# A change to a kernel

A Trainium2 kernel in raw Bass. Each change is traced through the code before it is run; then its result is given, and at the end why.

## The inputs

From the reference program:

~~~python
kernel_name = 'mk_seq_postln_d4_jaxref_r8_5e3ff8'
~~~

The reference program's inputs, by name, type and shape:

~~~text
L0_attn_hidden_states: float32 [1, 1024, 512]
L0_attn_up_w: float32 [128, 512]
L0_attn_gate_w: float32 [128, 512]
L0_attn_local_point: float32 [128]
L0_attn_local_approx_output: float32 [512, 128]
L0_attn_fuse_weight: float32 [512, 128, 6]
L0_attn_discount_factor: float32 [6]
L0_attn_ffn_gate_w: float32 [1248, 512]
L0_attn_ffn_up_w: float32 [1248, 512]
L0_attn_ffn_down_w: float32 [512, 1248]
L0_ffn_W_org: float32 [512, 512]
L0_ffn_lora_down: float32 [8, 512, 64]
L0_ffn_lora_up: float32 [8, 64, 512]
L0_ffn_lora_keys: float32 [8, 128]
L0_ffn_Wq: float32 [128, 512]
L1_attn_weight_qkv: float32 [6144, 512]
L1_attn_weight_proj: float32 [512, 4096]
L1_ffn_gate_w: int32 [512, 1792]
L1_ffn_gate_z: int32 [4, 1792]
L1_ffn_gate_s: float32 [4, 1792]
L1_ffn_up_w: int32 [512, 1792]
L1_ffn_up_z: int32 [4, 1792]
L1_ffn_up_s: float32 [4, 1792]
L1_ffn_down_w: int32 [1792, 512]
L1_ffn_down_z: int32 [14, 512]
L1_ffn_down_s: float32 [14, 512]
L2_attn_Win: float32 [64, 512]
L2_attn_bin: float32 [64]
L2_attn_ln1_w: float32 [4, 64]
L2_attn_ln1_b: float32 [4, 64]
L2_attn_phz_re: float32 [4, 64]
L2_attn_phz_im: float32 [4, 64]
L2_attn_lc_re: float32 [4, 64]
L2_attn_lc_im: float32 [4, 64]
L2_attn_sc_lin: float32 [4, 64]
L2_attn_ln2_w: float32 [4, 64]
L2_attn_ln2_b: float32 [4, 64]
L2_attn_W1: float32 [4, 256, 64]
L2_attn_b1: float32 [4, 256]
L2_attn_W2: float32 [4, 64, 256]
L2_attn_b2: float32 [4, 64]
L2_attn_lnl_w: float32 [64]
L2_attn_lnl_b: float32 [64]
L2_attn_Wout: float32 [512, 64]
L2_attn_bout: float32 [512]
L2_ffn_W_base: float32 [512, 512]
L2_ffn_b_base: float32 [512]
L2_ffn_A: float32 [64, 512]
L2_ffn_B: float32 [512, 64]
L2_ffn_WL: float32 [64, 512]
L2_ffn_WR: float32 [512, 64]
L3_attn_wq_w: float32 [512, 512]
L3_attn_wq_b: float32 [512]
L3_attn_wk_w: float32 [16, 512]
L3_attn_wk_b: float32 [16]
L3_attn_wv_w: float32 [16, 512]
L3_attn_wv_b: float32 [16]
L3_attn_wo_w: float32 [512, 512]
L3_attn_wo_b: float32 [512]
L3_ffn_w_gate: int32 [1376, 512]
L3_ffn_w_up: int32 [1376, 512]
L3_ffn_w_down: int32 [512, 1376]
L3_ffn_scale_gate: float32 []
L3_ffn_scale_up: float32 []
L3_ffn_scale_down: float32 []
~~~

## The kernel

This version passes the check below. Parts that the changes do not touch are left out, as marked.

~~~python
from contextlib import ExitStack
import numpy as np
import concourse.bass as bass
from concourse import mybir
F32 = mybir.dt.float32
F32R = mybir.dt.float32r
BF16 = mybir.dt.bfloat16
I32 = mybir.dt.int32
ALU = mybir.AluOpType
ACT = mybir.ActivationFunctionType
AX = mybir.AxisListType
P = 128
TOK = 1024
DIM = 512
NT = TOK // P
KC = DIM // P
HALF = 512
EPS = 1e-5
FFN_COUNTERS = ("x_hi", "x_lo", "w_hi", "w_lo", "gate_done", "up_done", "gated", "product", "wd_hi", "wd_lo",
                "h_hi", "h_lo", "h_used", "dequantised")
class Chip:
    def __init__(self, nc, ctx):
        self.nc, self.ctx = nc, ctx
        self.x_tok = self.sb("x_tok", [P, NT, DIM], F32)
        self.x_feat = self.sb("x_feat", [P, KC, TOK], F32)
        self.ident = self.sb("ident", [P, P], F32)
        self.stats = self.sb("ln_stats", [P, NT, 6], F32)
        self.mean_var = self.sb("ln_mean_var", [P, NT, 2], F32)
# ... lines 29 to 36 left out
        psum = ctx.enter_context(nc.psum_tensor("psum", [P, 8, 512], F32))
        self.bank = [psum[:, i, :] for i in range(8)]
    def sb(self, name, shape, dt, ctx=None):
        return (ctx or self.ctx).enter_context(self.nc.sbuf_tensor(name, shape, dt))
    def sem(self, name):
        return self.ctx.enter_context(self.nc.semaphore(name))
class Tail:
    NAMES = ("out_ready", "out_taken", "ln_step", "var_ready", "std_ready", "normed", "transposed", "feat_ready")
    def __init__(self, chip, out_bank, tr_bank, last=False):
        self.c, self.out_bank, self.tr_bank, self.last = chip, out_bank, tr_bank, last
        (self.out_ready, self.out_taken, self.ln_step, self.var_ready, self.std_ready, self.normed,
         self.transposed, self.feat_ready) = chip.tail_sems
        self.base = NT * chip.tails
        chip.tails += 1
# ... lines 51 to 53 left out
        def step(ins):
            c.ln_count += 1
            ins.then_inc(self.ln_step, 1)
            dve.wait_ge(self.ln_step, c.ln_count)
# ... lines 58 to 71 left out
    def act_std(self, act, t):
        c, nc = self.c, self.c.nc
        act.wait_ge(self.var_ready, self.base + t + 1)
        nc.scalar.activation(c.std[:, t:t + 1], c.mean_var[:, t, 1:2], ACT.Sqrt,
                             bias=c.eps[:, 0:1]).then_inc(self.std_ready, 1)
    def act_copy(self, act, t):
        c, nc = self.c, self.c.nc
        act.wait_ge(self.transposed, self.base + t + 1)
        src = self.tr_bank[t % 2][:, :].rearrange("p (k n) -> p k n", k=KC)
        nc.scalar.copy(c.x_feat[:, :, t * P:(t + 1) * P], src).then_inc(self.feat_ready, 1)
    def act(self, act):
        for t in range(NT):
            self.act_std(act, t)
            if t and not self.last:
                self.act_copy(act, t - 1)
        if not self.last:
            self.act_copy(act, NT - 1)
            act.wait_ge(self.feat_ready, self.base + NT)
    def pe(self, pe, t):
        c, nc = self.c, self.c.nc
        if self.last:
            return
        pe.wait_ge(self.normed, self.base + t + 1)
        if t + self.base >= 2:
            pe.wait_ge(self.feat_ready, self.base + t - 1)
        for k in range(KC):
            ins = nc.tensor.transpose(self.tr_bank[t % 2][:, k * P:(k + 1) * P],
                                      c.x_tok[:, t, k * P:(k + 1) * P], c.ident[:, :])
        ins.then_inc(self.transposed, 1)
def each_tile(eng, tiles, body):
    body(0, 0, True)
    body(1, 1, True)
    if tiles >= 4:
        with eng.Fori(1, tiles // 2) as i:
            body(2 * i, 0, False)
            body(2 * i + 1, 1, False)
    if tiles % 2:
        body(tiles - 1, 0, False)
def setup(c):
# ... lines 111 to 113 left out
    with nc.Block() as block:
        @block.gpsimd
        def _(pool):
            nc.gpsimd.memset(c.eps[:, :], EPS)
            nc.gpsimd.memset(c.ident[:, :], 0.0).then_inc(zeroed, 1)
            pool.wait_ge(zeroed, 1)
            nc.gpsimd.affine_select(out=c.ident[:, :], in_=c.ident[:, :], compare_op=ALU.not_equal, fill=1.0,
                                    base=0, pattern=[[-1, P]], channel_multiplier=1).then_inc(ready, 1)
            pool.wait_ge(ready, 1)
PASSES = ((0, 0), (0, 1), (1, 0))
class FfnFront:
    UP = 2 * KC * P
    def __init__(self, c, name, weights, zeros=None, scales=None, scale=None, down_too=True):
        self.c, self.scope, self.name = c, ExitStack(), name
        self.weights, self.zeros, self.scales, self.scale = weights, zeros, scales, scale
# ... lines 129 to 140 left out
    def load_tile(self, sp, f, slot):
        sp.dma_start(self.raw[:, slot, :], self.weights[f]).then_inc(self.loaded[slot], 16)
    def load_zeros_scales(self, sp, f):
        sp.dma_start(self.z_int[:, :], self.zeros[f].partition_broadcast(P)).then_inc(self.zs_loaded, 16)
        sp.dma_start(self.s_all[:, :], self.scales[f].partition_broadcast(P)).then_inc(self.zs_loaded, 16)
    def load_first(self, sp):
        self.load_tile(sp, 0, 0)
        if self.zeros is not None:
            self.load_zeros_scales(sp, 0)
        if self.scale is not None:
            for i, one in enumerate(self.scale):
                sp.dma_start(self.sc[:, i:i + 1], one.partition_broadcast(P)).then_inc(self.scale_loaded, 16)
        self.load_tile(sp, 1, 1)
def swiglu(c, front, down=None, last=None, x_loaded=None, first_loads=None, extra_loads=None,
# ... lines 155 to 161 left out
    with ExitStack() as own:
        def sb(n, shape, dt, scope=own):
            return c.sb(f"{name}_{n}", shape, dt, scope)
        def sem(n):
            return c.sem(f"{name}_{n}")
# ... lines 167 to 208 left out
        def split_w_down(engine, g, part):
            for f in groups[g]:
                if part == 0:
                    nc.scalar.copy(wd[:, 0, f, :], w_down[:, f, :]).then_inc(wd_hi, 1)
                else:
                    engine.wait_ge(wd_hi, base["wd_hi"] + f + 1)
                    nc.vector.tensor_tensor(wd[:, 1, f, :], w_down[:, f, :], wd[:, 0, f, :].bitcast(F32),
                                            ALU.subtract).then_inc(wd_lo, 1)
        with nc.Block() as block:
            if table is not None:
                @block.gpsimd
                def _(pool):
                    pool.wait_ge(x_lo, base["x_lo"] + 2)
                    table.pool(pool, lambda pool, f: pool.wait_ge(product, base["product"] + 2 * f + 2))
# ... lines 223 to 227 left out
                def load(f, slot, first):
                    if not first:
                        sp.wait_ge(w_lo, base["w_lo"] + f - 1)
                        front.load_tile(sp, f, slot)
                    if zeros is not None and not (first and slot == 0):
                        sp.wait_ge(zs_used, f)
                        front.load_zeros_scales(sp, f)
                    if first and slot == 1 and extra_loads is not None:
                        extra_loads(sp)
                    if first and slot == 1 and not quantised:
                        sp.dma_start(w_down[:, :, :], down).then_inc(down_loaded, 16)
# ... lines 239 to 303 left out
            def _(act):
                def split_x(half):
                    cols = slice(half * HALF, (half + 1) * HALF)
                    if x_loaded is not None:
                        act.wait_ge(x_loaded[half], 16)
                    nc.scalar.copy(x[:, 0, :, cols], c.x_feat[:, :, cols]).then_inc(x_hi, 1)
                def split_w_up(f, slot, first):
                    if quantised:
                        act.wait_ge(dequantised, base["dequantised"] + f + 1)
                    else:
                        act.wait_ge(loaded[slot], base["loaded"][slot] + 8 * (f - slot) + 16)
                    if not first:
                        act.wait_ge(up_done, base["up_done"] + 2 * f - 2)
                    nc.scalar.copy(w_up[:, slot, 0, :], stage[:, slot, 0:up_width]).then_inc(w_hi, 1)
                def silu(f, fresh=False):
                    for half in range(2):
                        act.wait_ge(gate_done, base["gate_done"] + 2 * f + half + 1)
                        if not (fresh and half == 0):
                            act.wait_ge(product, base["product"] + 2 * f + half)
                        nc.scalar.activation(gate[:, :], g_bank[half][:, :], ACT.Silu).then_inc(gated, 1)
                def tile(f, slot, first):
                    silu(f, first and slot == 0)
                    split_w_up(f + 2, slot, False)
                split_x(0)
                split_w_up(0, 0, True)
                split_x(1)
                split_w_up(1, 1, True)
                if extra_act is not None:
                    extra_act(act)
# ... lines 333 to 356 left out
            def _(dve):
                if scale is not None:
                    dve.wait_ge(scale_loaded, 16 * len(scale))
                def split_x(half):
                    dve.wait_ge(x_hi, base["x_hi"] + half + 1)
                    cols = slice(half * HALF, (half + 1) * HALF)
                    nc.vector.tensor_tensor(x[:, 1, :, cols], c.x_feat[:, :, cols], x[:, 0, :, cols].bitcast(F32),
                                            ALU.subtract).then_inc(x_lo, 1)
# ... lines 365 to 389 left out
                def multiply(f):
                    for half in range(2):
                        dve.wait_ge(gated, base["gated"] + 2 * f + half + 1)
                        dve.wait_ge(up_done, base["up_done"] + 2 * f + half + 1)
                        nc.vector.tensor_tensor(hidden[:, f, half * HALF:(half + 1) * HALF], gate[:, :],
                                                u_bank[half][:, :], ALU.mult).then_inc(product, 1)
                def tile(f, slot, first):
                    multiply(f)
                    split_w_up(f + 2, slot, False)
                split_w_up(0, 0, True)
                split_x(1)
                split_w_up(1, 1, True)
                if extra_dve is not None:
                    extra_dve(dve)
# ... lines 404 to 410 left out
                for t in range(NT):
# ... lines 412 to 414 left out
                    if t + 2 < NT:
                        split_h(dve, t + 2, 0, 1)
    for counter, times in (("x_hi", 2), ("x_lo", 2), ("w_hi", tiles), ("w_lo", tiles), ("gate_done", 2 * tiles),
                           ("up_done", 2 * tiles), ("gated", 2 * tiles), ("product", 2 * tiles),
                           ("wd_hi", tiles), ("wd_lo", tiles), ("h_hi", 2 * NT), ("h_lo", 2 * NT),
                           ("h_used", NT), ("dequantised", tiles if quantised else 0)):
        base[counter] += times
    for slot in range(2):
        base["loaded"][slot] += 16 * len(range(slot, tiles, 2))
def gradient_ffn(c, a):
    nc = c.nc
    G, GRAD_ORDER_MIN, THD = 6, 4, 2.5
    with ExitStack() as own:
        def sb(n, shape):
            return c.sb(f"series_{n}", shape, F32, own)
# ... lines 430 to 441 left out
        def stream(sp):
            sp.dma_start(w_proj[:, :, :, :], a["L0_proj"]).then_inc(proj_loaded, 16)
            for half in range(2):
                cols = slice(half * HALF, (half + 1) * HALF)
                sp.dma_start(c.x_feat[:, :, cols], a["x_feat"].rearrange("(k p) n -> p k n", p=P)[:, :, cols])\
                    .then_inc(x_loaded[half], 16)
        def loads(sp):
            sp.dma_start(point[:, :], a["L0_point"]).then_inc(small_loaded, 16)
            sp.dma_start(disc[:, :], a["L0_disc"].partition_broadcast(P)).then_inc(small_loaded, 16)
            sp.dma_start(w_fuse[:, :, :], a["L0_fuse"]).then_inc(fuse_loaded, 16)
            sp.dma_start(c.x_tok[:, :, :], a["x_tok"].rearrange("(t p) n -> p t n", p=P)).then_inc(tok_loaded, 16)
        def project(pe):
            pe.wait_ge(proj_loaded, 16)
            for half in range(2):
                pe.wait_ge(x_loaded[half], 16)
                for which in range(2):
                    for k in range(KC):
                        ins = nc.tensor.matmul(c.bank[4 + 2 * which + half][:, :], w_proj[:, which, k, :],
                                               c.x_feat[:, k, half * HALF:(half + 1) * HALF],
                                               start=k == 0, stop=k == KC - 1)
            ins.then_inc(projected, 1)
        def series(pe, t, bank):
            if t == 0:
                pe.wait_ge(fuse_loaded, 16)
                pe.wait_ge(step, G + 5)
            for m in range(G + 1):
                nc.tensor.matmul(bank[:, :], terms[:, m, t * P:(t + 1) * P], w_fuse[:, m, :],
                                 start=m == 0, stop=False)
        def ratios(act):
            act.wait_ge(diff_ready, 2)
            nc.scalar.activation(ratio[:, :], diff[:, :], ACT.Exp).then_inc(ratio_ready, 1)
        def make_terms(dve):
            count = 0
            def then(ins):
                nonlocal count
                count += 1
                ins.then_inc(step, 1)
                dve.wait_ge(step, count)
# ... lines 480 to 501 left out
def product_tiles(c, pe, tail, w, t, chunks=KC):
    nc = c.nc
    if t + tail.base >= 2:
        pe.wait_ge(tail.out_taken, tail.base + t - 1)
    for k in range(chunks):
        ins = nc.tensor.matmul(tail.out_bank[t % 2][:, :], c.x_feat[:, k, t * P:(t + 1) * P], w[:, k, :],
                               start=k == 0, stop=k == chunks - 1)
    ins.then_inc(tail.out_ready, 1)
def lora_then_single_key(c, a, load_ahead):
    nc = c.nc
    E, R, K = 8, 64, P
    RC = E * R // P
    KV, PER, SLOTS = 8, 4, 3
    with ExitStack() as own:
        def sb(n, shape):
            return c.sb(f"lora_{n}", shape, F32, own)
        def sem(n):
            return c.sem(f"lora_{n}")
# ... lines 520 to 536 left out
        COEFF_STEP = 6
        with nc.Block() as block:
            @block.sync
            def _(sp):
# ... lines 541 to 543 left out
                sp.dma_start(down[:, :, :], a["L0_lora_down"]).then_inc(w_loaded, 16)
                c.rot.load(sp, a)
                for g in range(KV):
                    if g >= SLOTS:
# ... lines 548 to 555 left out
            def _(pool):
                nc.gpsimd.memset(ones[:, :], 1.0).then_inc(ones_ready, 1)
            @block.tensor
            def _(pe):
# ... lines 560 to 565 left out
                pe.wait_ge(wide_ready, 1)
                nc.tensor.matmul(c.bank[1][:, 0:E], q_wide[:, :], keys[:, :], start=True, stop=True)\
                    .then_inc(scores_ready, 1)
                pe.wait_ge(w_loaded, 32)
# ... lines 570 to 599 left out
            def _(act):
# ... lines 601 to 612 left out
                tail.act(act)
                c.rot.act(act)
                tail_values.act(act)
            @block.vector
            def _(dve):
                count = 0
                def then(ins):
                    nonlocal count
                    count += 1
                    ins.then_inc(step, 1)
                    dve.wait_ge(step, count)
# ... lines 624 to 643 left out
                def add_heads(g):
                    dve.wait_ge(wo_loaded[g % SLOTS], 16 * (g // SLOTS + 1))
                    if g:
                        dve.wait_ge(summed, g)
                    nc.vector.tensor_tensor(pair[:, :, :], wo[:, g % SLOTS, 0:2, :], wo[:, g % SLOTS, 2:4, :],
                                            ALU.add).then_inc(paired, 1)
                    dve.wait_ge(paired, g + 1)
                    nc.vector.tensor_tensor(wo_sum[:, g, :], pair[:, 0, :], pair[:, 1, :], ALU.add)\
                        .then_inc(summed, 1)
# ... lines 653 to 664 left out
                add_heads(7)
                c.rot.dve(dve)
                for i in range(KC):
                    dve.wait_ge(merged, i + 1)
# ... lines 669 to 672 left out
    def __init__(self, c, own):
        self.base, self.bias = c.sb("two_base", [P, KC, DIM], F32, own), c.sb("two_bias", [P, DIM], F32, own)
        self.low, self.high = c.sb("two_low", [64, 2, DIM], F32, own), c.sb("two_high", [64, 2, DIM], F32, own)
        self.loaded, self.base_loaded = c.sem("two_loaded"), c.sem("two_base_loaded")
    def load(self, sp, a):
        sp.dma_start(self.low[:, :, :], a["L2_low"]).then_inc(self.loaded, 16)
        sp.dma_start(self.high[:, :, :], a["L2_high"]).then_inc(self.loaded, 16)
        sp.dma_start(self.base[:, :, :], a["L2_base"]).then_inc(self.base_loaded, 16)
        sp.dma_start(self.bias[:, :], a["L2_bias"].partition_broadcast(P)).then_inc(self.base_loaded, 16)
def two_loras(c, weights):
    nc = c.nc
    R, SCALING = 64, 16 / 64
    with ExitStack() as own:
        def sb(n, shape):
            return c.sb(f"two_{n}", shape, F32, own)
        def sem(n):
            return c.sem(f"two_{n}")
# ... lines 690 to 695 left out
        with nc.Block() as block:
            @block.tensor
            def _(pe):
                pe.wait_ge(summed, 2)
                for i in range(KC):
                    nc.tensor.matmul(c.bank[i][:, :], low_sum[:, i * P:(i + 1) * P], high_sum[:, :],
                                     start=True, stop=True).then_inc(delta_ready, 1)
                pe.wait_ge(eff_ready, KC)
                for t in range(NT):
                    product_tiles(c, pe, tail, w_eff, t)
                    if t:
                        tail.pe(pe, t - 1)
                tail.pe(pe, NT - 1)
            @block.scalar
            def _(act):
                tail.act(act)
            @block.vector
            def _(dve):
                dve.wait_ge(loaded, 32)
                for pair, total in ((low, low_sum), (high, high_sum)):
                    nc.vector.tensor_tensor(total[:, :], pair[:, 0, :], pair[:, 1, :], ALU.add).then_inc(summed, 1)
                dve.wait_ge(base_loaded, 32)
                for i in range(KC):
                    dve.wait_ge(delta_ready, i + 1)
                    nc.vector.scalar_tensor_tensor(w_eff[:, i, :], c.bank[i][:, :], SCALING, base[:, i, :],
                                                   ALU.mult, ALU.add).then_inc(eff_ready, 1)
                for t in range(NT):
                    tail.dve(dve, t, bias)
C_DIM, C_DEPTH, C_FF = 64, 4, 256
class Rotation:
    LEVELS = 10
    def __init__(self, c):
        self.c = c
        self.wave = c.sb("wave", [P, C_DEPTH, TOK], F32)
        self.decay = c.sb("decay", [P, C_DEPTH], F32)
        self.start = c.sb("scan_start", [P, C_DEPTH], F32)
        self.half_ready = c.sem("rot_done")
        self.other, self.tmp = (c.x_feat[:, 2 * i:2 * i + 2, :].rearrange("p a (b n) -> p (a b) n", b=2)
                                for i in range(2))
        self.par = c.sb("rot_par", [P, 4, C_DEPTH], F32)
        self.turn = c.sb("rot_turn", [P, self.LEVELS, 2, C_DEPTH], F32)
        self.small = c.sb("rot_small", [P, 8, C_DEPTH], F32)
        self.sign = c.sb("rot_sign", [P, 1], F32)
        self.loaded, self.step = c.sem("rot_loaded"), c.sem("rot_step")
        self.size_ready, self.root_ready = c.sem("rot_size"), c.sem("rot_root")
        self.decay_ready = c.sem("rot_decay")
        self.turns_ready, self.turn_step = c.sem("rot_turns"), c.sem("rot_turn_step")
    def load(self, sp, a):
        sp.dma_start(self.par[:, :, :], a["L2_par"]).then_inc(self.loaded, 16)
    def act(self, act):
        nc, small = self.c.nc, self.small
        act.wait_ge(self.size_ready, 1)
        nc.scalar.activation(small[:, 5, :], small[:, 4, :], ACT.Sqrt).then_inc(self.root_ready, 1)
        act.wait_ge(self.size_ready, 2)
        nc.scalar.activation(self.decay[:, :], small[:, 6, :], ACT.Tanh).then_inc(self.decay_ready, 1)
    def dve(self, dve):
        nc, small, par = self.c.nc, self.small, self.par
        count = 0
        def then(ins):
            nonlocal count
            count += 1
            ins.then_inc(self.turn_step, 1)
            dve.wait_ge(self.turn_step, count)
        tt, ts, stt = nc.vector.tensor_tensor, nc.vector.tensor_scalar, nc.vector.scalar_tensor_tensor
        big, zero, re, im, size, root, length = (small[:, i, :] for i in range(7))
        dve.wait_ge(self.loaded, 16)
        then(stt(re, par[:, 0, :], -1.0, par[:, 0, :], ALU.mult, ALU.max))
        then(stt(im, par[:, 1, :], -1.0, par[:, 1, :], ALU.mult, ALU.max))
        then(tt(big, re, im, ALU.max))
        then(ts(zero, big, 0.0, None, ALU.is_equal))
        then(tt(length, big, zero, ALU.add))
        then(nc.vector.reciprocal(size, length))
        then(tt(re, par[:, 0, :], size, ALU.mult))
        then(tt(im, par[:, 1, :], size, ALU.mult))
        then(tt(re, re, zero, ALU.add))
        then(tt(size, re, re, ALU.mult))
        then(tt(root, im, im, ALU.mult))
        tt(size, size, root, ALU.add).then_inc(self.size_ready, 1)
        dve.wait_ge(self.root_ready, 1)
        then(tt(length, big, root, ALU.mult))
        nc.vector.tensor_copy(length, length).then_inc(self.size_ready, 1)
        then(nc.vector.reciprocal(size, root))
        then(tt(re, re, size, ALU.mult))
        then(tt(im, im, size, ALU.mult))
        then(tt(size, re, re, ALU.mult))
        then(tt(root, im, im, ALU.mult))
        then(tt(size, size, root, ALU.add))
        then(ts(size, size, -0.5, 1.5, ALU.mult, ALU.add))
        turn = self.turn
        then(tt(turn[:, 0, 0, :], re, size, ALU.mult))
        then(tt(turn[:, 0, 1, :], im, size, ALU.mult))
        for n in range(1, self.LEVELS):
            cos, sin = turn[:, n - 1, 0, :], turn[:, n - 1, 1, :]
            then(tt(re, cos, cos, ALU.mult))
            then(tt(im, sin, sin, ALU.mult))
            then(tt(turn[:, n, 0, :], re, im, ALU.subtract))
            then(stt(turn[:, n, 1, :], cos, 2.0, sin, ALU.mult, ALU.mult))
        nc.vector.tensor_copy(re, re).then_inc(self.turns_ready, 1)
    def pool(self, pool, after_tile):
        nc, wave, other, tmp = self.c.nc, self.wave, self.other, self.tmp
        in_one_tile = {7: 3, 8: 2, 9: 1}
        count = 0
        def then(ins):
            nonlocal count
            count += 1
            ins.then_inc(self.step, 1)
            pool.wait_ge(self.step, count)
        mul = nc.gpsimd.tensor_tensor
        for half, (re, im, sign) in enumerate(((1.0, 0.0, 1.0), (0.0, 1.0, -1.0))):
            rows = slice(half * C_DIM, (half + 1) * C_DIM)
            nc.gpsimd.memset(wave[rows, :, 0:1], re)
            nc.gpsimd.memset(other[rows, :, 0:1], im)
            then(nc.gpsimd.memset(self.sign[rows, :], sign))
        pool.wait_ge(self.turns_ready, 1)
        tile = 0
        for level in range(self.LEVELS):
            n, ops = 1 << level, 0
            def paced(ins):
                nonlocal ops, tile
                then(ins)
                ops += 1
                if level in in_one_tile and ops % in_one_tile[level] == 0:
                    after_tile(pool, tile)
                    tile += 1
            cos, sin = (self.turn[:, level, i, :].unsqueeze(2).to_broadcast([P, C_DEPTH, n]) for i in range(2))
            src, dst = slice(0, n), slice(n, 2 * n)
            paced(mul(tmp[:, :, src], other[:, :, src], sin, ALU.mult))
            paced(mul(wave[:, :, dst], wave[:, :, src], cos, ALU.mult))
            paced(mul(wave[:, :, dst], wave[:, :, dst], tmp[:, :, src], ALU.subtract))
            if level < self.LEVELS - 1:
                paced(mul(tmp[:, :, src], wave[:, :, src], sin, ALU.mult))
                paced(mul(other[:, :, dst], other[:, :, src], cos, ALU.mult))
                paced(mul(other[:, :, dst], other[:, :, dst], tmp[:, :, src], ALU.add))
        pool.wait_ge(self.loaded, 16)
        then(mul(tmp[:, :, 0], self.par[:, 2, :], wave[:, :, 1], ALU.mult))
        then(mul(tmp[:, :, 1], self.par[:, 3, :], other[:, :, 1], ALU.mult))
        then(mul(tmp[:, :, 0], tmp[:, :, 0], tmp[:, :, 1], ALU.subtract))
        nc.gpsimd.tensor_scalar(self.start[:, :], tmp[:, :, 0], self.sign[:, 0:1], None, ALU.mult)\
            .then_inc(self.half_ready, 1)
def conv_stack(c, a, load_ahead):
    nc, rot = c.nc, c.rot
    FT = C_FF // P
    LOW = C_DIM
    ONE = 96
    with ExitStack() as own:
        def sb(n, shape):
            return c.sb(f"conv_{n}", shape, F32, own)
        def sem(n):
            return c.sem(f"conv_{n}")
        packed = sb("packed", [P, KC * LOW + C_DEPTH * FT * LOW + 4 * C_DEPTH + 2])
        w_in = packed[:, 0:KC * LOW].rearrange("p (k d) -> p k d", k=KC)
        at = KC * LOW + C_DEPTH * FT * LOW
        w2 = packed[:, KC * LOW:at].rearrange("p (i f d) -> p i f d", i=C_DEPTH, f=FT)
        cols = packed[:, at:at + 4 * C_DEPTH].rearrange("p (i n) -> p i n", i=C_DEPTH)
        last_cols = packed[0:LOW, at + 4 * C_DEPTH:]
        high = sb("high", [ONE + 1, C_DEPTH * C_FF + DIM])
        w1_all = high[:, 0:C_DEPTH * C_FF].rearrange("p (i f) -> p i f", i=C_DEPTH)
        w_out = high[:, C_DEPTH * C_FF:]
        w1 = sb("w1", [ONE + 1, C_FF])
        col = sb("col", [P, 4])
        rows = sb("rows", [P, 2 * C_DEPTH + 1, LOW])
        fold = sb("fold", [P, LOW])
        fold_sc = sb("fold_sc", [P, C_DEPTH, LOW])
        h, centred, square = sb("h", [P, NT, LOW]), sb("centred", [P, NT, LOW]), sb("square", [P, NT, LOW])
        twice = sb("twice", [P, NT, 2, LOW])
        total, mean, var, rstd = sb("total", [P, NT]), sb("mean", [P, NT]), sb("var", [P, NT]), sb("rstd", [P, NT])
        power = sb("power", [P, NT])
        y, turned, state, back = sb("y", [P, TOK]), sb("turned", [P, TOK]), sb("state", [P, TOK]), sb("back", [P, TOK])
        normed2, hidden = sb("normed2", [ONE + 1, TOK]), sb("hidden", [P, FT, TOK])
        tail = Tail(c, c.bank[4:6], c.bank[6:8])
        tr_bank, half_bank, ff_bank = c.bank[0:2], (c.bank[2], c.bank[7]), c.bank[3:7]
        HT = NT // 2
        in_loaded, loaded, const = sem("in_loaded"), sem("loaded"), sem("const")
        step, h_in = sem("step"), sem("h_in")
        var_ready, rstd_ready = sem("var_ready"), sem("rstd_ready")
        normed, turned_up, y_ready = sem("normed"), sem("transposed"), sem("y_ready")
        back_ready, conv_ready = sem("back_ready"), sem("conv_ready")
        w1_ready, ff_ready, hidden_ready, mlp_ready = sem("w1_ready"), sem("ff_ready"), sem("hidden"), sem("mlp")
        n2_ready, col_ready = sem("n2_ready"), sem("col_ready")
        LOADS = 16 * 3
        with nc.Block() as block:
            @block.sync
            def _(sp):
                sp.dma_start(packed[:, 0:KC * LOW], a["C_packed"][:, 0:KC * LOW]).then_inc(in_loaded, 16)
                sp.dma_start(rows[:, :, :], a["C_rows"].partition_broadcast(P)).then_inc(loaded, 16)
                sp.dma_start(packed[:, KC * LOW:], a["C_packed"][:, KC * LOW:]).then_inc(loaded, 16)
                sp.dma_start(high[:, :], a["C_high"]).then_inc(loaded, 16)
                load_ahead(sp)
            @block.gpsimd
            def _(pool):
                nc.gpsimd.memset(power[:, :], -0.5).then_inc(const, 1)
                pool.wait_ge(const, 1)
                nc.gpsimd.memset(normed2[LOW:ONE + 1, :], 0.0).then_inc(const, 1)
                pool.wait_ge(const, 2)
                nc.gpsimd.memset(fold[:, :], 0.0).then_inc(const, 1)
                pool.wait_ge(const, 3)
                nc.gpsimd.memset(normed2[ONE:ONE + 1, :], 1.0).then_inc(const, 1)
                pool.wait_ge(const, 4)
                nc.gpsimd.affine_select(out=fold[:, :], in_=fold[:, :], compare_op=ALU.not_equal, fill=1.0,
                                        base=0, pattern=[[-1, LOW]], channel_multiplier=1).then_inc(const, 1)
                pool.wait_ge(const, 5)
                nc.gpsimd.affine_select(out=fold[:, :], in_=fold[:, :], compare_op=ALU.not_equal, fill=1.0,
                                        base=-LOW, pattern=[[-1, LOW]], channel_multiplier=1).then_inc(const, 1)
                pool.wait_ge(const, 6)
                pool.wait_ge(loaded, LOADS)
                for i in range(C_DEPTH):
                    ins = nc.gpsimd.tensor_tensor(fold_sc[:, i, :], fold[:, :], rows[:, C_DEPTH + i, :], ALU.mult)
                ins.then_inc(const, 1)
                def root(n):
                    for half in range(2):
                        tiles = slice(half * HT, (half + 1) * HT)
                        pool.wait_ge(var_ready, 2 * n + half + 1)
                        nc.gpsimd.tensor_tensor(rstd[:, tiles], var[:, tiles], power[:, tiles], ALU.pow)\
                            .then_inc(rstd_ready, 1)
                def prepare(i, first):
                    if not first:
                        pool.wait_ge(ff_ready, 4 * i)
                    nc.gpsimd.tensor_copy(w1[:, :], w1_all[:, i, :]).then_inc(w1_ready, 1)
                    if not first:
                        pool.wait_ge(hidden_ready, 4 * i)
                    nc.gpsimd.tensor_copy(col[:, :], cols[:, i, :]).then_inc(col_ready, 1)
                    root(2 * i)
                    root(2 * i + 1)
                prepare(0, True)
                with pool.Fori(1, C_DEPTH) as i:
                    prepare(i, False)
                root(2 * C_DEPTH)
            @block.tensor
            def _(pe):
                pe.wait_ge(in_loaded, 16)
                for t in range(NT):
                    for k in range(KC):
                        ins = nc.tensor.matmul(half_bank[t // HT][:, t % HT * LOW:(t % HT + 1) * LOW],
                                               c.x_feat[:, k, t * P:(t + 1) * P], w_in[:, k, :],
                                               start=k == 0, stop=k == KC - 1)
                ins.then_inc(h_in, 1)
                def transposes(n):
                    for half in range(2):
                        pe.wait_ge(normed, 2 * n + half + 1)
                        for t in range(NT // 2):
                            ins = nc.tensor.transpose(tr_bank[half][:, t * P:(t + 1) * P],
                                                      twice[:, half * NT // 2 + t, :, :]
                                                      .rearrange("p a d -> p (a d)"), c.ident[:, :])
                        ins.then_inc(turned_up, 1)
                def layer(i):
                    transposes(2 * i)
                    for half in range(2):
                        pe.wait_ge(back_ready, 2 * i + half + 1)
                        for t in range(half * NT // 2, (half + 1) * NT // 2):
                            ins = nc.tensor.matmul(half_bank[half][:, t % HT * LOW:(t % HT + 1) * LOW],
                                                   back[:, t * P:(t + 1) * P], fold_sc[:, i, :],
                                                   start=True, stop=True)
                        ins.then_inc(conv_ready, 1)
                    transposes(2 * i + 1)
                    pe.wait_ge(w1_ready, i + 1)
                    for half in range(2):
                        pe.wait_ge(n2_ready, 2 * i + half + 1)
                        for f in range(FT):
                            nc.tensor.matmul(ff_bank[2 * half + f][:, :], w1[:, f * P:(f + 1) * P],
                                             normed2[:, half * HALF:(half + 1) * HALF],
                                             start=True, stop=True).then_inc(ff_ready, 1)
                    for half in range(2):
                        pe.wait_ge(hidden_ready, 4 * i + 2 * half + 2)
                        for t in range(half * NT // 2, (half + 1) * NT // 2):
                            for f in range(FT):
                                ins = nc.tensor.matmul(half_bank[half][:, t % HT * LOW:(t % HT + 1) * LOW],
                                                       hidden[:, f, t * P:(t + 1) * P], w2[:, i, f, :],
                                                       start=f == 0, stop=f == FT - 1)
                        ins.then_inc(mlp_ready, 1)
                pe.wait_ge(const, 7)
                with pe.Fori(0, C_DEPTH) as i:
                    layer(i)
                transposes(2 * C_DEPTH)
                pe.wait_ge(n2_ready, 2 * C_DEPTH + 2)
                for t in range(NT):
                    if t >= 2:
                        pe.wait_ge(tail.out_taken, tail.base + t - 1)
                    nc.tensor.matmul(tail.out_bank[t % 2][:, :], normed2[:, t * P:(t + 1) * P], w_out[:, :],
                                     start=True, stop=True).then_inc(tail.out_ready, 1)
                    if t:
                        tail.pe(pe, t - 1)
                tail.pe(pe, NT - 1)
            @block.scalar
            def _(act):
                act.wait_ge(loaded, LOADS)
                def affine(n, weight, bias):
                    for half in range(2):
                        act.wait_ge(turned_up, 2 * n + half + 1)
                        nc.scalar.activation(normed2[0:LOW, half * HALF:(half + 1) * HALF], tr_bank[half][0:LOW, :],
                                             ACT.Identity, scale=weight, bias=bias).then_inc(n2_ready, 1)
                with act.Fori(0, C_DEPTH) as i:
                    act.wait_ge(col_ready, i + 1)
                    for half in range(2):
                        act.wait_ge(turned_up, 4 * i + half + 1)
                        nc.scalar.activation(y[:, half * HALF:(half + 1) * HALF], tr_bank[half][:, :], ACT.Silu,
                                             scale=col[:, 0:1], bias=col[:, 1:2])\
                            .then_inc(y_ready, 1)
                    affine(2 * i + 1, col[0:LOW, 2:3], col[0:LOW, 3:4])
                    for half in range(2):
                        for f in range(FT):
                            act.wait_ge(ff_ready, 4 * i + 2 * half + f + 1)
                            nc.scalar.activation(hidden[:, f, half * HALF:(half + 1) * HALF],
                                                 ff_bank[2 * half + f][:, :], ACT.Silu)\
                                .then_inc(hidden_ready, 1)
                affine(2 * C_DEPTH, last_cols[:, 0:1], last_cols[:, 1:2])
                tail.act(act)
            @block.vector
            def _(dve):
                state_of = {"count": 0, "base": 0}
                def then(ins):
                    state_of["count"] += 1
                    ins.then_inc(step, 1)
                    dve.wait_ge(step, state_of["base"] + state_of["count"])
                tt, ts = nc.vector.tensor_tensor, nc.vector.tensor_scalar
                def tiles(half):
                    return slice(half * HT, (half + 1) * HT)
                def by_tile(x, half):
                    return x[:, tiles(half)].unsqueeze(2).to_broadcast([P, HT, LOW])
                def flat(half):
                    return h[:, tiles(half), :].rearrange("p t d -> p (t d)")
                def norm(n, copies, update=None):
                    for half in range(2):
                        at = tiles(half)
                        if update is not None:
                            update(half)
                        then(nc.vector.tensor_reduce(total[:, at], h[:, at, :], AX.X, ALU.add))
                        then(ts(mean[:, at], total[:, at], 1.0 / LOW, None, ALU.mult))
                        then(tt(centred[:, at, :], h[:, at, :], by_tile(mean, half), ALU.subtract))
                        then(tt(square[:, at, :], centred[:, at, :], centred[:, at, :], ALU.mult))
                        then(nc.vector.tensor_reduce(total[:, at], square[:, at, :], AX.X, ALU.add))
                        ts(var[:, at], total[:, at], 1.0 / LOW, EPS, ALU.mult, ALU.add).then_inc(var_ready, 1)
                    for half in range(2):
                        at = tiles(half)
                        dve.wait_ge(rstd_ready, 2 * n + half + 1)
                        for j in range(copies):
                            ins = tt(twice[:, at, j, :], centred[:, at, :], by_tile(rstd, half), ALU.mult)
                        ins.then_inc(normed, 1)
                dve.wait_ge(loaded, LOADS)
                dve.wait_ge(rot.half_ready, 1)
                dve.wait_ge(rot.decay_ready, 1)
                dve.wait_ge(h_in, 1)
                for half in range(2):
                    then(tt(h[:, tiles(half), :], half_bank[half][:, 0:HT * LOW].rearrange("p (t d) -> p t d", t=HT),
                            rows[:, 2 * C_DEPTH, :].unsqueeze(1).to_broadcast([P, HT, LOW]), ALU.add))
                norm(0, 2)
                PRE, STEPS = state_of["count"], 30
                with dve.Fori(0, C_DEPTH) as i:
                    state_of["count"], state_of["base"] = PRE, STEPS * i
                    for half in range(2):
                        part = slice(half * HALF, (half + 1) * HALF)
                        dve.wait_ge(y_ready, 2 * i + half + 1)
                        then(tt(turned[:, part], y[:, part], rot.wave[:, i, part], ALU.mult))
                        before = rot.start[:, bass.ds(i, 1)] if half == 0 else state[:, HALF - 1:HALF]
                        then(nc.vector.tensor_tensor_scan(state[:, part],
                                                          rot.decay[:, bass.ds(i, 1)].to_broadcast([P, HALF]),
                                                          turned[:, part], before, ALU.mult, ALU.add))
                        tt(back[:, part], state[:, part], rot.wave[:, i, part], ALU.mult).then_inc(back_ready, 1)
                    def add_conv(half):
                        dve.wait_ge(conv_ready, 2 * i + half + 1)
                        then(tt(flat(half), flat(half), half_bank[half][:, 0:HT * LOW], ALU.add))
                    def add_mlp(half):
                        dve.wait_ge(mlp_ready, 2 * i + half + 1)
                        then(tt(flat(half), flat(half), half_bank[half][:, 0:HT * LOW], ALU.add))
                        then(tt(h[:, tiles(half), :], h[:, tiles(half), :],
                                rows[:, bass.ds(i, 1), :].to_broadcast([P, HT, LOW]), ALU.add))
                    norm(2 * i + 1, 1, add_conv)
                    norm(2 * i + 2, 2, add_mlp)
                    assert state_of["count"] == PRE + STEPS, state_of
                state_of["count"], state_of["base"] = PRE + STEPS * C_DEPTH, 0
                for t in range(NT):
                    tail.dve(dve, t)
HEADS, HD = 32, 16
PROBS = 11
PAIRS = HEADS // 2
SPLIT = 3 * 2 * HD
SHIFTED = SPLIT + 4
def attention_plan():
    order = list(range(NT - 1, -1, -1))
    def max_units(i):
        keys = (order[i] + 1) * P
        found = []
        for lo in range(0, keys, HALF):
            n = min(HALF, keys - lo)
            per = HALF // n
            found += [(range(h, min(h + per, HEADS)), lo, n) for h in range(0, HEADS, per)]
        return [(i, *unit) for unit in found]
    plan, pending, step, value_lag = [], [], 0, 4
    n_max = n_score = 0
    def later(steps, *event):
        pending.append((step + steps, event))
    def flush(everything=False):
        while pending and (everything or min(pending)[0] <= step):
            at = pending.index(min(pending, key=lambda x: x[0]))
            _, event = pending.pop(at)
            plan.append(event)
            if event[0] == "value" and event[4] and event[3] % 4 == 3:
                later(3, "heads", event[1], event[3] // 4)
            elif event[0] == "heads" and event[2] == 1:
                later(2, "turn", event[1])
            elif event[0] == "turn":
                later(2, "project", event[1])
            elif event[0] == "project":
                later(3, "std", event[1])
            elif event[0] == "std":
                later(1, "norm", event[1])
            elif event[0] == "norm":
                later(3, "feat", event[1])
    todo = [unit for i in range(NT) for unit in max_units(i)]
    def next_max():
        nonlocal n_max
        i, *unit = todo.pop(0)
        plan.append(("max", i, n_max, *unit))
        n_max += 1
        if not todo or todo[0][0] != i:
            plan.append(("shift", i))
            later(2, "shift_rows", i)
    early, late = [], []
    for n in range(2 * KC):
        into = early if n < KC else late
        into += [("query", n, k) for k in range(KC)] + [("split", n)]
        if n == 0:
            into += [("turn_values", 0)]
        if n % KC:
            into += [("spread", 4 * (n - 1) + j) for j in range(4)]
        if n % KC == KC - 1:
            into += [("spread", 4 * n + j) for j in range(4)]
    plan += early
    first = len(max_units(0))
    for n in range(first):
        next_max()
        while late and len(late) > 45 * (first - 1 - n) // first:
            plan.append(late.pop(0))
    pending.clear()
    plan.append(("shift_rows", 0))
    ahead = 0
    for i, qt in enumerate(order):
        for n in range(8 * (qt + 1)):
            four, kt, u = n // (4 * (qt + 1)), n // 4 % (qt + 1), n % 4
            u += 4 * four
            plan.append(("score", i, n_score, u, kt))
            if u % 4 == 3:
                for back in (3, 2, 1, 0):
                    later(value_lag, "value", i, n_score - back, u - back, kt == qt, kt)
            n_score += 1
            step += 1
            for _ in range(2 if i == 0 and n % 5 == 4 else 1):
                if todo:
                    next_max()
            flush()
        rest = [p for p in pending if p[1] == ("shift_rows", i + 1)]
        for p in rest:
            pending.remove(p)
            plan.append(p[1])
    step += 1000
    flush(everything=True)
    while pending:
        flush(everything=True)
    return order, plan
class AttentionWeights:
    def __init__(self, c, own):
        def sb(n, shape):
            return c.sb(f"mqa_{n}", shape, F32, own)
        self.wq, self.wo = sb("wq", [P, KC, DIM]), sb("wo", [P, KC, DIM])
        self.wk = sb("wk", [P, KC, P])
        self.bq, self.bk, self.bo = sb("bq", [P, KC]), sb("bk", [P, 1]), sb("bo", [P, DIM])
        self.w_loaded, self.wo_loaded = c.sem("mqa_w_loaded"), c.sem("mqa_wo_loaded")
    def load(self, sp, a):
        for dst, src in ((self.wk, "A_wk"), (self.bk, "A_bk"), (self.wq, "A_wq"), (self.bq, "A_bq")):
            sp.dma_start(dst[:], a[src]).then_inc(self.w_loaded, 16)
        sp.dma_start(self.wo[:, :, :], a["A_wo"]).then_inc(self.wo_loaded, 16)
        sp.dma_start(self.bo[:, :], a["A_bo"].partition_broadcast(P)).then_inc(self.wo_loaded, 16)
def causal_attention(c, weights, load_ahead):
    nc = c.nc
    order, plan = attention_plan()
    EARLY = ("query", "split", "turn_values", "spread")
    TURNS = ("shift_rows", "heads", "turn", "project", "feat")
    turn_use = {e: n for n, e in enumerate(e for e in plan if e[0] in TURNS)}
    SCALE = HD ** -0.5
    HIDE = -3.0e38
    with ExitStack() as own:
        def sb(n, shape, dt=F32, scope=own):
            return c.sb(f"mqa_{n}", shape, dt, scope)
        def sem(n):
            return c.sem(f"mqa_{n}")
# ... lines 1180 to 1189 left out
        both = sb("both", [P, HEADS])
# ... lines 1191 to 1204 left out
        SPREAD_BANKS, QUERY_BANKS = c.bank[2:4], c.bank[4:6]
# ... lines 1206 to 1219 left out
        def cols(t):
            return slice(t * P, (t + 1) * P)
        with nc.Block() as block:
            @block.sync
            def _(sp):
                load_ahead(sp)
                for event in plan:
                    if event[0] == "shift_rows":
                        i = event[1]
                        sp.wait_ge(turn_taken, turn_use[event] + 1)
                        sp.dma_start(stack[SPLIT:SHIFTED, :, cols(order[i])].bitcast(F32), rows[:, i % 2, :].bitcast(F32))\
                            .then_inc(rows_sent[i % 2], 16)
# ... lines 1232 to 1269 left out
            def _(pe):
# ... lines 1271 to 1279 left out
                for event in plan:
# ... lines 1281 to 1294 left out
                    elif kind == "turn_values":
                        for t in range(NT):
                            ins = nc.tensor.transpose(c.bank[6][:, t * 2 * HD:(t + 1) * 2 * HD],
                                                      k_full[SPLIT:P, cols(t)], c.ident[SPLIT:P, SPLIT:P])
                        ins.then_inc(v_turned, 1)
                    elif kind == "spread":
# ... lines 1301 to 1309 left out
                    elif kind == "max":
# ... lines 1311 to 1322 left out
                        if len(heads) == 1:
                            ins = nc.tensor.matmul(out[:, 0:width], stack[0:SPLIT, heads[0] // 2, cols(qt)],
                                                   keys[0:SPLIT, heads[0] % 2, lo:lo + width],
                                                   start=True, stop=not masked)
                        else:
                            for at in range(0, len(heads), 2):
# ... lines 1329 to 1332 left out
                        if masked:
                            diag = out[:, 0:len(heads) * width].rearrange("p (h k) -> p h k", k=width)
                            ins = nc.tensor.matmul(diag[:, :, width - P:width], ident_b[:, :],
                                                   hide_k[:, 0:len(heads), :], start=False, stop=True)
                        ins.then_inc(max_ready, 1)
                    elif kind == "shift_rows":
                        pe.wait_ge(shift_ready, i + 1)
                        nc.tensor.transpose(turn_bank[0:4 * PAIRS, 0:P],
                                            shift[:, i % 2, :, :, :].rearrange("p h s j -> p (h s j)").bitcast(F32),
                                            c.ident[:, :]).then_inc(shift_turned, 1)
                    elif kind == "score":
                        _, _, n, u, kt = event
# ... lines 1345 to 1352 left out
                        ins = nc.tensor.matmul(score_bank[n % 3], keys[0:SHIFTED, head, cols(kt)],
                                               stack[0:SHIFTED, 4 * g:4 * g + 4, cols(qt)],
                                               start=True, stop=True)
                        ins.then_inc(score_ready, 1)
                    elif kind == "value":
# ... lines 1358 to 1367 left out
                    elif kind == "heads":
                        four = 2 * i + event[2]
                        pe.wait_ge(o_copied, four + 1)
                        for j in range(4):
                            ins = nc.tensor.transpose(turn_bank[:, cols(j)], o_sb[:, four % 2, cols(j)], c.ident[:, :])
                        ins.then_inc(heads_turned, 1)
                    elif kind == "turn":
                        pe.wait_ge(turn_taken, turn_use[("heads", i, 1)] + 1)
                        for k in range(KC):
                            ins = nc.tensor.transpose(turn_bank[:, cols(k)], attn[:, i % 2, cols(k)], c.ident[:, :])
                        ins.then_inc(turned, 1)
                    elif kind == "project":
# ... lines 1380 to 1386 left out
                    elif kind == "feat":
                        pe.wait_ge(normed, i + 1)
                        for k in range(KC):
                            ins = nc.tensor.transpose(turn_bank[:, cols(k)], c.x_tok[:, qt, cols(k)], c.ident[:, :])
                        ins.then_inc(feat_turned, 1)
            @block.scalar
# ... lines 1393 to 1448 left out
            def _(dve):
                count = 0
                def then(ins):
                    nonlocal count
                    count += 1
                    ins.then_inc(step, 1)
                    dve.wait_ge(step, count)
                tt, ts, stt = nc.vector.tensor_tensor, nc.vector.tensor_scalar, nc.vector.scalar_tensor_tensor
                columns = c.ident[:, :].rearrange("p (j r) -> p j r", j=4)
                nc.vector.memset(spread[:, :, :, :].bitcast(F32), 0.0).then_inc(spread_built, 1)
                dve.wait_ge(spread_built, 1)
                nc.vector.tensor_copy(spread[:, :, 0, 0:64].rearrange("p j (a r) -> p j a r", a=2),
                                      columns.unsqueeze(2).to_broadcast([P, 4, 2, 32])).then_inc(spread_built, 1)
                nc.vector.tensor_copy(spread[:, :, 1, 64:96], columns).then_inc(spread_built, 1)
                nc.vector.tensor_reduce(head_rows[:, :], c.ident[:, :].rearrange("p (s h r) -> p h s r", h=2, r=HD),
                                        AX.XY, ALU.add).then_inc(head_rows_built, 1)
                dve.wait_ge(head_rows_built, 1)
# ... lines 1466 to 1541 left out
def build(nc, a, out):
    with ExitStack() as ctx:
        c = Chip(nc, ctx)
        setup(c)
        gradient_ffn(c, a)
        c.rot = Rotation(c)
        front1 = FfnFront(c, "L1_ffn", a["L1_w"], zeros=a["L1_z"], scales=a["L1_s"])
        lora_then_single_key(c, a, front1.load_first)
        swiglu(c, front1, table=c.rot)
        front3 = FfnFront(c, "L3_ffn", a["L3_w"], scale=[a["L3_scale_gate"], a["L3_scale_up"], a["L3_scale_down"]])
        with ExitStack() as scope:
# ... lines 1553 to 1555 left out
                def load_both(sp):
                    loras.load(sp, a)
                    attention.load(sp, a)
# ... lines 1559 to 1562 left out
def up_tiles(w, tiles):
    w = np.asarray(w)
    w = np.pad(w, ((0, 0), (0, tiles * P - w.shape[1])))
    return w.reshape(KC, P, tiles, P).transpose(2, 1, 0, 3).reshape(tiles, P, KC * P)
def down_tiles(w, tiles):
    w = np.asarray(w)
    return np.pad(w, ((0, tiles * P - w.shape[0]), (0, 0))).reshape(tiles, P, w.shape[1])
def chunks(w):
    return w.reshape(-1, P, w.shape[1]).transpose(1, 0, 2)
# ... lines 1572 to 1626 left out
def kernel(**inputs):
    import concourse.bacc as bacc
    from concourse.bass_utils import run_bass_kernel_spmd
    nc = bacc.Bacc("TRN2", target_bir_lowering=False, num_devices=1)
    arrays = {f"in_{k}": np.ascontiguousarray(v) for k, v in layout(inputs).items()}
    args = {k[3:]: nc.dram_tensor(k, v.shape, mybir.dt.from_np(v.dtype), kind="ExternalInput").ap()
            for k, v in arrays.items()}
    out = nc.dram_tensor("out_0_dram", (TOK, DIM), F32, kind="ExternalOutput").ap()
    build(nc, args, out)
    r = run_bass_kernel_spmd(nc, [arrays], core_ids=[0])
    return r.results[0]["out_0_dram"].reshape(1, TOK, DIM)
~~~

## The check

Each version is built for the chip and then run in the instruction-level simulator with its race detector on. The run must end, and the outputs must be finite and agree with the reference within bounds. A version can fail by a data race, a semaphore race, a deadlock, NaN or inf, wrong values, a read of memory that it has not written, or a refusal by the build. The simulator fills memory that was never written with NaN and refuses most reads of bytes that still belong to an earlier tile.

## Change 1, to the kernel above

~~~diff
--- before.py
+++ after.py
@@ -929,6 +929,10 @@
                                                c.x_feat[:, k, t * P:(t + 1) * P], w_in[:, k, :],
                                                start=k == 0, stop=k == KC - 1)
                 ins.then_inc(h_in, 1)
+                def keep_busy(times):
+                    for _ in range(times):
+                        nc.tensor.matmul(half_bank[0][:, 256:512], c.ident[:, :], rot.wave[:, 0, 0:256],
+                                         start=True, stop=True)
                 def transposes(n):
                     for half in range(2):
                         pe.wait_ge(normed, 2 * n + half + 1)
@@ -939,6 +943,7 @@
                         ins.then_inc(turned_up, 1)
                 def layer(i):
                     transposes(2 * i)
+                    keep_busy(4)
                     for half in range(2):
                         pe.wait_ge(back_ready, 2 * i + half + 1)
                         for t in range(half * NT // 2, (half + 1) * NT // 2):
@@ -946,6 +951,7 @@
                                                    back[:, t * P:(t + 1) * P], fold_sc[:, i, :],
                                                    start=True, stop=True)
                         ins.then_inc(conv_ready, 1)
+                    keep_busy(7)
                     transposes(2 * i + 1)
                     pe.wait_ge(w1_ready, i + 1)
                     for half in range(2):
@@ -962,6 +968,7 @@
                                                        hidden[:, f, t * P:(t + 1) * P], w2[:, i, f, :],
                                                        start=f == 0, stop=f == FT - 1)
                         ins.then_inc(mlp_ready, 1)
+                    keep_busy(9)
                 pe.wait_ge(const, 7)
                 with pe.Fori(0, C_DEPTH) as i:
                     layer(i)
~~~

### Trace

1. Hunks, in order.
 - Hunk 1 defines `keep_busy(times)`: each trip is an fp32 matmul into `half_bank[0][:, 256:512]`, which is `c.bank[2]`, bytes 1024 to 2047. It reads `c.ident` and `rot.wave[:, 0, 0:256]`, has `start=True, stop=True`, and carries no wait and no increment.
 - Hunk 2 adds `keep_busy(4)` after `transposes(2 * i)`.
 - Hunk 3 adds `keep_busy(7)` after the second `conv_ready` increment.
 - Hunk 4 adds `keep_busy(9)` after the second `mlp_ready` increment.

2. Are the operands legal? The stationary operand is [128, 128], the moving one [128, 256], and the output [128, 256] fp32 inside one 2 KiB bank. Both inputs are in SBUF and start at partition 0. This closes at the shapes.

3. Has `rot.wave[:, 0, 0:256]` been written? `Rotation.pool` memsets column 0 on rows 0:64 and 64:128. Levels 0 to 7 then write `dst = slice(n, 2n)`, so columns 1 to 255 are filled by level 7. It ran in `swiglu(c, front1, table=c.rot)`. The last operation there increments `half_ready`, on which only DVE waits here. PE first reaches `keep_busy` after `pe.wait_ge(normed, 1)` and `(normed, 2)`, and DVE increments `normed` only after `dve.wait_ge(rot.half_ready, 1)`. Each wave write was itself followed by a wait on `step` in the pool stream. The read is ordered. `ident` is already read by the transposes.

4. Does `start=True` damage a sum? The Trainium skill's page on PSUM says such a matmul clears the written-bits of the whole bank over its quadrants, columns 0:256 included. The only accumulating group in bank 2 inside the loop is the MLP pair f=0, f=1, which PE issues with no `keep_busy` between them. Conv matmuls are single. Data in 0:256 is not cleared. No wrong value comes from this.

5. Do semaphore counts move? No new increment exists. `conv_ready` reaches 2i+2, `ff_ready` 4i+4 and `mlp_ready` 2i+2 per trip as before, so no wait changes.

6. Does `keep_busy(4)` meet a reader of bank 2? For i=0, DVE reads bank 2 in the initial `h` add, passes `then(...)`, and only afterwards runs `norm(0, 2)`. PE has waited for `normed` 2. For i=1, `add_mlp(0)` of trip 0 comes before the `normed` values 5 and 6 that `transposes(2)` awaits. For i=3 these are 13 and 14. The read is complete in every trip; closed by `pe.wait_ge(normed, 2 * n + half + 1)`.

7. Does `keep_busy(7)` meet one? At i=0, PE writes conv half 0 to bank 2 (`conv_ready` 1), half 1 to bank 7 (`conv_ready` 2), then at once issues seven writes to bank 2. DVE, in `add_conv(0)`, does `dve.wait_ge(conv_ready, 1)` and reads `half_bank[0][:, 0:256]`, also bank 2. The next PE wait is `pe.wait_ge(normed, 3)` inside `transposes(1)`, placed after the seven matmuls. Nothing holds them until the DVE read ends.
 The time overlap is realistic: DVE has to finish `back` half 1 before `add_conv(0)`, and that same completion releases PE's half 1, four matmuls of 64 columns. The seven matmuls then follow while a 256-column read runs or has yet to run. The same holds for i=1 (`conv_ready` 3) and i=3 (`conv_ready` 7).

8. Do disjoint columns save it? The columns are 256:512 against 0:256, so no byte is shared. The PSUM page states that two engines on the same bank and 32-partition quadrant collide even at disjoint columns, with a hardware error and wrong read data. Both accesses span all 128 partitions, so all four quadrants are shared. The unchanged code keeps halves in separate banks, `(c.bank[2], c.bank[7])`, although 8 tiles of 64 columns would fit one bank; there, PE writes 7 while DVE reads 2.

9. `keep_busy(9)`: PE increments `mlp_ready` to 2i+1, then to 2i+2, and writes bank 2 nine times. DVE's `add_mlp(0)` waits for `mlp_ready` 2i+1 and reads bank 2. At i=0 the next PE wait is `normed` 5, after the nine. This is a second unordered pair. After i=3, the tail uses banks 4 to 7, so nothing further joins.

10. Forecast. Values, counts, initialisation and operands hold. The fault is the unordered pair of PE writes to bank 2 in `keep_busy(7)` and DVE's read in `add_conv(0)`, met first in trip 0; the pair in `keep_busy(9)` follows. The residual doubt is whether the detector judges by bank or by bytes, since no byte is shared. By bank it reports a PSUM conflict.

Verdict before the run: it fails with a data race (chance of passing: 22 in 100).

### Result

The version failed with a data race.

~~~text
PsumBankConflict: PSUM bank conflict (core 0): PE WRITE(psum) and the earlier DVE READ(psum) both use PSUM bank 2, partitions 0-31, and nothing orders them: the earlier instruction is DVE instruction #471 and engine PE is only synchronized with DVE instructions through #470.
Prior Instruction I-3788 : DVE TensorTensor wait:S[conv_conv_ready]>=R[DVE_tmp_3743] out=[dt.float32@conv_h_set:[[512, 128], [1, 256]]] in=[dt.float32@conv_h_set:[[512, 128], [1, 256]], dt.float32@psum_set+1024:[[4096, 128], [1, 256]]] op=AluOpType.add  update:S[conv_step]++1
Current Instruction I-3458 :  PE Matmult out=[dt.float32@psum_set+1280:[[4096, 128], [1, 256]]] in=[dt.float32@wave_set:[[4096, 128], [1, 256]], dt.float32@ident_set:[[128, 128], [1, 128]]] start_tensor_calc=True stop_tensor_calc=True tile_size=(128, 128) tile_position=(0, 0) 
~~~

## Trying a fix

Step 7 found it: DVE instruction #471 is `add_conv` reading bank 2 at +1024; PE's unordered write at +1280 is `keep_busy(7)`, covered only through #470. Step 9 holds likewise. The output needs a bank with finished readers at all three calls: `ff_bank[0]`, bank 3.

~~~diff
--- before.py
+++ after.py
@@ -932,5 +932,5 @@
                 def keep_busy(times):
                     for _ in range(times):
-                        nc.tensor.matmul(half_bank[0][:, 256:512], c.ident[:, :], rot.wave[:, 0, 0:256],
+                        nc.tensor.matmul(ff_bank[0][:, 256:512], c.ident[:, :], rot.wave[:, 0, 0:256],
                                          start=True, stop=True)
                 def transposes(n):
~~~

Bank 3 is read only by ACT's `hidden` activation in this loop, and PE waits for `hidden_ready` 4i + 2 and 4i + 4 before `keep_busy(9)`, so the next trip's calls are covered too. The next `ff_bank[0]` matmul overwrites the filler before ACT reads it. Counts and space stay unchanged. Trip 0 relies on the previous block's end, as the present bank writes do; that leaves a small doubt. Chance of passing: 93 in 100.

The patched version passed the check.

The run confirms bank 3 for all three calls together; none was tested alone, and the patched version was not run on a chip. The patch cures the fault and gives up no call or overlap, only the target bank. "The next `ff_bank[0]` matmul overwrites the filler" does not hold for the last `keep_busy(9)`, after which nothing in the block reads bank 3. PE waits for both DVE adds would also order the pairs, but would hold the fillers back.

## Why change 1 failed

The Trainium skill's PSUM page gives the rule: two engines may not touch one bank and 32-partition quadrant at once, even at disjoint columns. In the original kernel the next PE write to bank 2 after the conv matmuls, the MLP matmul, stood behind the `normed`, `n2_ready` and `hidden_ready` waits.

On a chip, by the same page, an overlap raises `PSUM_COLLISION` and mostly returns wrong read data.

The trace in hindsight. The forecast was right. Step 7 decided it, and step 8 supplied the bank rule. Step 3 has a false phrase: "Each wave write was itself followed by a wait on `step`". The memset of `wave[rows, :, 0:1]` has no increment of its own; only the later `self.sign` memset goes through `then`. The ordering of the PE read still rests on `half_ready` and `normed`, and this error did not touch the verdict. The result settles step 10's doubt: the checker judges by bank. The second pair, in step 9, was not run on its own; the patched version lacks it, since bank 3 has no DVE reader in the loop.

To carry over. When filler matmuls are added on PE, list every read or write by another engine of any part of the target PSUM bank in the quadrants that the filler writes, not just of the target columns. For each one, find what orders it: a PE wait that retires it before the filler, or a wait that holds it until the filler is done.
